# A change to a kernel

A Trainium2 kernel in raw Bass. Each change is traced through the code before it is run; then its result is given, and at the end why.

## The inputs

The reference program's inputs, by name, type and shape:

~~~text
x: float32 [8, 512, 256]
ctx_1024: float32 [8, 1024, 256]
mask_1x1xSxS2_bk1: bool [1, 1, 512, 1024]
L0_xattn_w_q: float32 [256, 1024]
L0_xattn_w_k: float32 [256, 1024]
L0_xattn_w_v: float32 [256, 1024]
L0_xattn_w_o: float32 [1024, 256]
L0_ffn_kernel: float32 [256, 256]
L0_ffn_bias: float32 [256]
L0_ffn_a: float32 [256, 16]
L0_ffn_b: float32 [16, 256]
~~~

## The kernel

This version passes the check below. Parts that the changes do not touch are left out, as marked.

~~~python
import concourse.bass as bass
from concourse import mybir
from contextlib import ExitStack
fp32 = mybir.dt.float32
fp16 = mybir.dt.float16
i32 = mybir.dt.int32
u8 = mybir.dt.uint8
ALU = mybir.AluOpType
ACT = mybir.ActivationFunctionType
AX = mybir.AxisListType
P = 128
EPS = 1e-5
# ... lines 13 to 19 left out
WS = 64.0
def xattn_ffn(nc, x, ctx_in, mask, w_q, w_k, w_v, w_o, kern, bias, lora_a, lora_b, out):
    B, S, D = x.shape
    K = ctx_in.shape[1]
    HD = w_q.shape[1]
    DH = 64
    H = HD // DH
    R = lora_a.shape[1]
    ST, KT, DT, HT = S // P, K // P, D // P, HD // P
    NG = H // GROUP
    PV_BEHIND, HALF_BUFS, TURN_BUFS = 3, 3, 4
# ... lines 31 to 40 left out
    with es:
        def sb(name, shape, dt=fp32):
            return es.enter_context(nc.sbuf_tensor(name, shape, dt))
        def sem(name):
            return es.enter_context(nc.semaphore(name))
        ident = sb("ident", [P, P])
# ... lines 47 to 56 left out
        bias_all = sb("bias_all", [P, D])
# ... lines 58 to 64 left out
        arena = sb("arena", [P, ARENA // 4])
# ... lines 66 to 68 left out
            def take(self, shape, dt=fp32):
                n = 1
                for s in shape:
                    n *= s
                words = n if dt in (fp32, i32) else n // 2
                a = arena[:, self.at:self.at + words]
                self.at += words
                assert self.at * 4 <= ARENA, self.at * 4
                if dt != fp32:
                    a = a.bitcast(dt)
                names = [f"a{i}" for i in range(len(shape))]
                if len(shape) == 1:
                    return a
                return a.rearrange(f"p ({' '.join(names)}) -> p {' '.join(names)}",
                                   **{m: s for m, s in zip(names[1:], shape[1:])})
# ... lines 84 to 89 left out
        g_x = g.take([ST, D])
        g_c = g.take([KT, D])
        g_xn = g.take([ST, D])
# ... lines 93 to 100 left out
        g_o = g.take([HD])
# ... lines 102 to 109 left out
        g_x1 = g.take([D])
        g_x1b = g.take([D])
        g_x2 = g.take([D])
        g_x2T = g.take([DT, P])
        g_y = g.take([2, D])
# ... lines 115 to 121 stand in the diff
        f_ffn_lo = f.take([DT, D], fp16)
        c_in = [f.take([2, D]) for _ in range(2)]
        x_in = f.take([ST, D])
        xn = f.take([ST, D])
        xT_hi = f.take([DT, S], fp16)
        xT_lo = f.take([DT, S], fp16)
        cT_hi = f.take([DT, 2, WINDOW], fp16)
        cT_lo = f.take([DT, 2, WINDOW], fp16)
        f_k = [f.take([2, HT, WINDOW], fp16) for _ in range(2)]
        v_hi = [f.take([H, DH + 1], fp16) for _ in range(2)]
        v_lo = [f.take([H, DH + 1], fp16) for _ in range(2)]
        vr = [f.take([H, DH + 1], fp16) for _ in range(2)]
        an = Layout()
        an.at = f.at
# ... lines 136 to 142 left out
        probs = [f.take([GROUP, WINDOW]) for _ in range(2)]
        p_half = [f.take([3, GROUP, P], fp16) for _ in range(HALF_BUFS)]
# ... lines 145 to 150 stand in the diff
        x1 = f.take([D])
        x1b = [f.take([D]) for _ in range(2)]
        x2 = f.take([D])
        x2T_hi = f.take([DT, P], fp16)
        x2T_lo = f.take([DT, P], fp16)
        spare = mask_u8.rearrange("p t k -> p (t k)").bitcast(fp32).rearrange("p (i d) -> p i d", d=D)
# ... lines 157 to 171 left out
        ps_a = es.enter_context(nc.psum_tensor("ps_a", [P, 2, 1024], fp32))
        gp_s = ps_a
        ps_b = [es.enter_context(nc.psum_tensor(f"ps_b{i}", [P, 512], fp32)) for i in range(4)]
# ... lines 175 to 179 left out
        p_lora, p_bias = ps_b[0], ps_a[:, 1, 512:1024]
        p_item = ps_b[1:4]
# ... lines 182 to 194 left out
        ffn_max_all = sem("ffn_max_all")
        aT_made = sem("aT_made")
# ... lines 197 to 202 stand in the diff
        g_ones = sem("g_ones")
        gx_loaded = sem("gx_loaded")
# ... lines 205 to 229 left out
        split_hi = sem("split_hi")
        split_lo = [sem(f"split_lo{i}") for i in range(4)]
        scaled = sem("scaled")
        ffn_split = sem("ffn_split")
        ffn_steps = sem("ffn_steps")
# ... lines 235 to 241 left out
        xn_made = sem("xn_made")
        item_made = sem("item_made")
        item_hi = sem("item_hi")
        item_done = sem("item_done")
# ... lines 246 to 273 left out
        for t in range(KT):
            for c in range(HD // 512):
# ... lines 276 to 280 left out
        def item_evacuation(eng, kind, i, j, src, copy, scale_copy):
# ... lines 282 to 291 left out
        NS = ST * NG
        NT = B * ST
        LAST = B * NS
        SLOTS = LAST + 3 * NG
        LANES = 3
        PROJ = [["c", "x0"], ["x1"], ["k0"], ["k1", "k2"],
                ["k3", "q0"], [], ["q1"], ["q2"],
                ["q3", "q4"], [], ["q5"], ["q6"],
# ... lines 300 to 306 stand in the diff
            late = [(name, k // NG - back) for name, back in LATE[k % NG] if 0 <= k // NG - back < NT]
            return proj, late
        items_at, hi_at = [len(ALL_PROJ)], [len(ALL_PROJ)]
        for k in range(SLOTS):
            proj, late = slot_items(k)
            assert len(proj) + len(late) <= LANES
            items_at.append(items_at[k] + len(proj) + len(late))
            hi_at.append(hi_at[k] + len(proj) + sum(name in SPLIT for name, _ in late))
        class Slot:
            def __init__(self, k):
                self.k = k
                self.u, self.batch, self.par = k % NS, k // NS, k // NS % 2
                self.t, self.g = self.u // NG, self.u % NG
                self.proj, self.late = slot_items(k)
                self.norm_ahead = k < LAST - 2 * NS
            def before(self):
                return Slot(self.k - 1)
            def bank(self, i):
                return (items_at[self.k] + i) % LANES
            def item(self, i, more=0):
                return items_at[self.k] + i + more
            def hi_item(self, i, more=0):
                return hi_at[self.k] + i + more
        class Start:
            k, batch, par, proj = -1, -1, 1, ALL_PROJ
            def item(self, i, more=0):
                return i + more
# ... lines 334 to 360 stand in the diff
            sp.dma_start(x_in, x_v[1]).then_inc(x_loaded, 16)
# ... lines 362 to 368 left out
            def slot(s):
                if s.k < LAST:
                    turn_probs(s.k)
                if s.u == 1 and s.norm_ahead:
                    sp.wait_ge(xn_made, ST * (s.batch + 2))
                    sp.dma_start(x_in, x_v[s.batch + 2]).then_inc(x_loaded, 16)
# ... lines 375 to 383 left out
            for k in range(SLOTS):
                slot(Slot(k))
            for i in range(2):
                sp.wait_ge(out_stored[i], 16 * (NT // 2 + 1))
        def fast_pool(pool):
# ... lines 389 to 394 left out
            def norm(n):
# ... lines 396 to 398 left out
                nc.gpsimd.tensor_tensor(ln_shift, ln_minus, ln_rstd, ALU.mult).then_inc(ln_rstd_made, 1)
            def rest_parts(i):
                return p_half[i][:, 2].rearrange("p e (c k) -> p e c k", c=P // REST)
            def split_probs(k):
# ... lines 403 to 413 left out
                nc.gpsimd.tensor_tensor(lo_main, main, hi_main, ALU.subtract)
                pool.wait_ge(p_hi_made, 2 * k + 2)
                nc.gpsimd.tensor_tensor(rests[:, :, 2, :], rest, rests[:, :, 0, :], ALU.subtract).then_inc(p_lo_made, 1)
# ... lines 417 to 423 stand in the diff
            def slot(s):
# ... lines 425 to 427 left out
                if s.g == 2 and 0 <= tile < NT:
                    pool.wait_ge(t_var_made, tile + 1)
                    nc.gpsimd.tensor_tensor(t_rstd, t_var, neg_half[:, 0:1], ALU.pow).then_inc(t_pow_made, 1)
                    pool.wait_ge(t_pow_made, tile + 1)
# ... lines 432 to 438 stand in the diff
            for k in range(SLOTS):
                slot(Slot(k))
        def fast_act(act):
            def item(s, i, name):
                par = 1 - s.par
                kind, j = name[0], int(name[1:] or 0)
                act.wait_ge(item_made, s.item(i, 1))
                bank = p_item[s.bank(i)]
                if kind == "c":
                    src = bank[:, :].rearrange("p (d t k) -> p d t k", d=DT, t=2)
                    nc.scalar.activation(cT_hi[:, :, :, 0:P], src, ACT.Copy)
                    ins = nc.scalar.activation(cT_hi[:, :, 0, P:WINDOW], src[:, :, 1, 0:REST], ACT.Copy)
                elif kind == "x":
                    ins = nc.scalar.activation(xT_hi[:, j, :], bank[:, :], ACT.Copy)
                elif kind == "k":
                    a, z = K_TILES * j, K_TILES * (j + 1)
                    ins = nc.scalar.activation(
                        f_k[par][:, 0, a:z, :],
                        bank[:, 0:(z - a) * WINDOW].rearrange("p (m k) -> p m k", m=z - a), ACT.Copy)
                elif kind == "v":
                    n = H // 2
                    ins = nc.scalar.activation(v_hi[par][:, n * j:n * (j + 1), 0:DH],
                                               bank[:, :].rearrange("p (h d) -> p h d", h=n), ACT.Copy,
                                               scale=span[:, KEEP:KEEP + 1])
                elif kind == "r":
                    n = H // 2
                    ins = nc.scalar.activation(vr[par][:, n * j:n * (j + 1), 0:DH],
                                               bank[:, :].rearrange("p (h d) -> p h d", h=n), ACT.Copy,
                                               scale=span[:, REST_KEEP:REST_KEEP + 1])
                else:
                    ins = nc.scalar.activation(f_q[par][:, 0, j, :], bank[:, :], ACT.Copy)
                ins.then_inc(item_hi, 1)
            def exps(k):
                act.wait_ge(max_made, k + 1)
                if k >= 2:
                    act.wait_ge(p_lo_made, k - 1)
                for h in range(GROUP):
                    ins = nc.scalar.activation(probs[k % 2][:, h, :],
                                               p_scores[k % 2][:, h % 2, h // 2 * WINDOW:(h // 2 + 1) * WINDOW],
                                               ACT.Exp, bias=neg_max[k % 2][:, h:h + 1], scale=F_EXP)
                ins.then_inc(exp_made, 1)
            def norm_apply(t, n):
                act.wait_ge(ln_rstd_made, n)
                nc.scalar.activation(xn[:, t, :], x_in[:, t, :], ACT.Identity, bias=ln_shift[:, t:t + 1],
                                     scale=ln_rstd[:, t:t + 1]).then_inc(xn_made, 1)
            def tail_item(s, i, name):
                act.wait_ge(item_made, s.item(i, 1))
                bank = p_item[s.bank(i)]
                if name == "n":
                    ins = nc.scalar.activation(x2T_hi.rearrange("p t q -> p (t q)"), bank[:, 0:D], ACT.Copy)
                else:
                    m = slice(HT // 2 * int(name[1]), HT // 2 * (int(name[1]) + 1))
                    ins = nc.scalar.activation(oT_hi[:, m, :].rearrange("p t q -> p (t q)"), bank[:, :], ACT.Copy)
# ... lines 492 to 504 stand in the diff
                for name, tile in s.late:
                    if name == "n":
                        act.wait_ge(t_rstd_made, tile + 1)
                        nc.scalar.activation(x2, x1, ACT.Identity, bias=t_shift[:, :], scale=t_rstd[:, :]) \
                            .then_inc(x2_made, 1)
                if s.k < LAST - 1:
                    exps(s.k + 1)
                for i, name in enumerate(s.proj):
                    item(s, i, name)
                for i, (name, _) in enumerate(s.late):
                    if name in SPLIT:
                        tail_item(s, len(s.proj) + i, name)
                if s.norm_ahead and s.u >= NS - ST:
                    norm_apply(s.u - (NS - ST), s.batch + 3)
            for k in range(SLOTS):
                slot(Slot(k))
        def fast_dve(dve):
            links = [0]
            def link(ins):
                links[0] += 1
                ins.then_inc(f_chain, 1)
                dve.wait_ge(f_chain, links[0])
# ... lines 527 to 541 left out
            def item(s, i, name):
                par = 1 - s.par
                kind, j = name[0], int(name[1:] or 0)
                dve.wait_ge(item_hi, s.hi_item(i, 1))
# ... lines 546 to 553 left out
                elif kind == "k":
                    a, z = K_TILES * j, K_TILES * (j + 1)
                    ins = nc.vector.tensor_tensor(
                        f_k[par][:, 1, a:z, :],
                        bank[:, 0:(z - a) * WINDOW].rearrange("p (m k) -> p m k", m=z - a),
                        f_k[par][:, 0, a:z, :], ALU.subtract)
                elif kind == "v":
                    n = H // 2
                    ins = nc.vector.scalar_tensor_tensor(
                        out=v_lo[par][:, n * j:n * (j + 1), 0:DH], in0=bank[:, :].rearrange("p (h d) -> p h d", h=n),
                        scalar=span[:, KEEP:KEEP + 1], in1=v_hi[par][:, n * j:n * (j + 1), 0:DH], op0=ALU.mult,
                        op1=ALU.subtract)
                elif kind == "r":
                    n, low = H // 2, slice(REST, 2 * REST)
                    ins = nc.vector.scalar_tensor_tensor(
                        out=vr[par][low, n * j:n * (j + 1), 0:DH],
                        in0=bank[low, :].rearrange("p (h d) -> p h d", h=n), scalar=span[low, REST_KEEP:REST_KEEP + 1],
                        in1=vr[par][low, n * j:n * (j + 1), 0:DH], op0=ALU.mult, op1=ALU.subtract)
                else:
                    ins = nc.vector.tensor_tensor(f_q[par][:, 1, j, :], bank[:, :], f_q[par][:, 0, j, :],
                                                  ALU.subtract)
                ins.then_inc(item_done, 1)
            def maxima(k):
                dve.wait_ge(scored, k + 1)
                link(nc.vector.tensor_reduce(
                    p_max[k % 2].rearrange("p (i e) -> p e i", e=2),
# ... lines 580 to 603 stand in the diff
                bank = p_item[s.bank(i)]
                if name in SPLIT:
                    split_before = sum(other in SPLIT for other, _ in s.late[:i - len(s.proj)])
                    dve.wait_ge(item_hi, s.hi_item(len(s.proj) + split_before, 1))
                else:
                    dve.wait_ge(item_made, s.item(i, 1))
                if name[0] == "o":
                    m = slice(HT // 2 * int(name[1]), HT // 2 * (int(name[1]) + 1))
                    nc.vector.tensor_tensor(oT_lo[:, m, :].rearrange("p t q -> p (t q)"), bank[:, :],
                                            oT_hi[:, m, :].rearrange("p t q -> p (t q)"), ALU.subtract) \
                        .then_inc(item_done, 1)
                elif name == "n":
                    nc.vector.tensor_tensor(x2T_lo.rearrange("p t q -> p (t q)"), bank[:, 0:D],
                                            x2T_hi.rearrange("p t q -> p (t q)"), ALU.subtract).then_inc(item_done, 1)
                elif name == "w":
# ... lines 619 to 621 left out
                    nc.vector.scalar_tensor_tensor(out=x1, in0=bank[:, 0:D], scalar=1.0 / (WS * WS),
                                                   in1=x_res[:, tile % 2], op0=ALU.mult, op1=ALU.add) \
                        .then_inc(item_done, 1)
                    dve.wait_ge(item_done, s.item(i, 1))
                    link(nc.vector.bn_stats(t_stats, x1))
                    nc.vector.memset(wait_slot[:, :], 0.0)
                    link(nc.vector.bn_aggr(t_mv, t_stats))
                    nc.vector.tensor_scalar(t_minus, t_mv[:, 0:1], -1.0, None, ALU.mult)
                    nc.vector.tensor_scalar(t_var, t_mv[:, 1:2], EPS, None, ALU.add).then_inc(t_var_made, 1)
                else:
                    dve.wait_ge(x1b_made, tile + 1)
                    dve.wait_ge(out_stored[tile % 2], 16 * (tile // 2 + 1))
                    nc.vector.tensor_tensor(y[:, tile % 2], bank[:, 0:D], x1b[tile % 2], ALU.add).then_inc(out_made, 1)
                    dve.wait_ge(out_made, tile + 1)
                    dve.sem_inc(item_done, 1)
            def slot(s):
# ... lines 638 to 666 left out
        def fast_pe(pe):
            def wt(i, half):
                return (w_hi, w_lo)[half][i].rearrange("p (t n) -> p t n", t=HT if i == 3 else DT)
            def halves(dst, terms, first=True, last=True):
                n = 3 * len(terms)
                for j, (a_hi, a_lo, b_hi, b_lo) in enumerate(terms):
                    for i, (a, c) in enumerate(((a_hi, b_hi), (a_hi, b_lo), (a_lo, b_hi))):
                        at = 3 * j + i
                        mm = nc.tensor.matmul(dst, a, c, start=(first and at == 0), stop=(last and at == n - 1))
                return mm
            def claim(s, i):
                if s.k >= 0 or i >= LANES:
                    pe.wait_ge(item_done, s.item(i, 1 - LANES))
                return p_item[s.bank(i)]
            def item(s, i, name):
                kind, j = name[0], int(name[1:] or 0)
                bank = claim(s, i)
                if kind == "c":
                    b = s.batch + 1
                    pe.wait_ge(gathered[b % 2], 32 * (b // 2 + 1))
                    for d in range(DT):
                        for part in range(2):
                            mm = nc.tensor.transpose(bank[:, (2 * d + part) * P:(2 * d + part + 1) * P],
                                                     c_in[b % 2][:, part, d * P:(d + 1) * P], ident[:, :])
                elif kind == "x":
                    pe.wait_ge(xn_made, ST * (s.batch + 2))
                    for t in range(ST):
                        mm = nc.tensor.transpose(bank[:, t * P:(t + 1) * P], xn[:, t, j * P:(j + 1) * P], ident[:, :])
                elif kind == "k":
                    a, z = K_TILES * j, K_TILES * (j + 1)
                    for m in range(a, z):
                        cols = slice(m * P, (m + 1) * P)
                        mm = halves(bank[:, (m - a) * WINDOW:(m - a + 1) * WINDOW],
                                    [(wt(1, 0)[:, d, cols], wt(1, 1)[:, d, cols], cT_hi[:, d, 0, :],
                                      cT_lo[:, d, 0, :]) for d in range(DT)])
                elif kind == "q":
                    cols = slice(j * P, (j + 1) * P)
                    mm = halves(bank[:, :], [(wt(0, 0)[:, d, cols], wt(0, 1)[:, d, cols], xT_hi[:, d, :],
                                              xT_lo[:, d, :]) for d in range(DT)])
                else:
                    part = 0 if kind == "v" else 1
                    cols = slice(j * 512, (j + 1) * 512)
                    mm = halves(bank[:, :], [(cT_hi[:, d, part, 0:P], cT_lo[:, d, part, 0:P], wt(2, 0)[:, d, cols],
                                              wt(2, 1)[:, d, cols]) for d in range(DT)])
                mm.then_inc(item_made, 1)
# ... lines 712 to 718 stand in the diff
                par, t, grp = k // NS % 2, k % NS // NG, k % NG
                if t == 0:
                    pe.wait_ge(item_done, queries_done(k // NS, grp))
                if k >= 2:
                    pe.wait_ge(exp_made, k - 1)
                for i in range(2):
                    m = 2 * grp + i
                    for q_half, k_half in ((0, 0), (0, 1), (1, 0)):
                        for e in range(2):
                            own = slice(e * DH, (e + 1) * DH)
                            mm = nc.tensor.matmul(p_scores[k % 2][:, e, i * WINDOW:(i + 1) * WINDOW],
                                                  f_q[par][own, q_half, m, t * P:(t + 1) * P],
                                                  f_k[par][own, k_half, m, :],
                                                  start=(q_half + k_half == 0), stop=(q_half == 1))
                mm.then_inc(scored, 1)
            def weighted_values(k):
                par, grp = k // NS % 2, k % NG
# ... lines 736 to 738 left out
                turn, cols = pT[k % TURN_BUFS], DH + 1
                for e in range(GROUP):
                    h, dst = grp * GROUP + e, p_out[:, e * cols:(e + 1) * cols]
                    halves(dst, [(turn[:, 0, e, :], turn[:, 1, e, :], v_hi[par][:, h, :], v_lo[par][:, h, :])],
                           last=False)
                    mm = nc.tensor.matmul(dst, turn[:, 2, e, :], vr[par][:, h, :], start=False, stop=True)
# ... lines 745 to 760 stand in the diff
                    pe.wait_ge(attn_made, NG * tile + (2 if name == "o0" else 4))
                    for m in range(HT // 2):
                        c = int(name[1]) * HT // 2 + m
# ... lines 764 to 769 stand in the diff
                elif name == "n":
                    pe.wait_ge(x2_made, tile + 1)
# ... lines 772 to 777 stand in the diff
                mm.then_inc(item_made, 1)
            def slot(s):
                if s.k < LAST - 2:
                    scores(s.k + 2)
                if 0 <= s.k - PV_BEHIND < LAST:
                    weighted_values(s.k - PV_BEHIND)
                for i, name in enumerate(s.proj):
                    item(s, i, name)
                for i, (name, tile) in enumerate(s.late):
                    tail_item(s, len(s.proj) + i, name, tile)
            for k in range(SLOTS):
                slot(Slot(k))
# ... lines 790 to 798 stand in the diff
            after_setup(sp)
# ... lines 800 to 807 left out
                    sp.dma_start(out_v[b, t], g_y[:, t % 2, :]).then_inc(y_stored[t % 2], 16)
# ... lines 809 to 815 stand in the diff
                pool.wait_ge(g_var, b * (ST + 1) + 1)
                nc.gpsimd.tensor_tensor(rstd[:, :], var_eps[:, :], neg_half[:, :], ALU.pow).then_inc(g_rstd, 1)
                for t in range(ST):
# ... lines 819 to 822 left out
                    nc.gpsimd.tensor_tensor(g_x1b[:, :], g_x1[:, :], bias_all[:, :], ALU.add).then_inc(g_x1b_made, 1)
        def general_act(act):
# ... lines 825 to 827 left out
            with act.Fori(0, B) as b:
                for n in range(1, NI, 2):
                    kind, i, j = ITEMS[n]
                    act.wait_ge(g_item_made, b * NI + (n + 1))
                    item_evacuation(act, kind, i, j, gp_t[1],
                                    lambda o, s: nc.scalar.activation(o, s, ACT.Copy),
                                    lambda o, s: nc.scalar.activation(o, s, ACT.Copy, scale=SCALE)) \
                        .then_inc(g_item_act, 1)
                for u in range(NU):
# ... lines 837 to 839 left out
                    act.wait_ge(g_probsT, b * NU + (u + 2))
# ... lines 841 to 846 stand in the diff
            nc.vector.tensor_copy(g_mask, mask_u8[:, :, :]).then_inc(g_setup, 1)
            dve.wait_ge(g_setup, 1)
            nc.vector.tensor_scalar(g_mask, g_mask, MASKED, None, ALU.mult).then_inc(g_setup, 1)
# ... lines 850 to 852 left out
            nc.vector.tensor_scalar(g_nan, g_nan, MASKED, 0.0, ALU.mult, ALU.mult).then_inc(g_setup, 1)
            dve.wait_ge(g_setup, 4)
            LINKS = ST + 1 + NU + ST * 2
            with dve.Fori(0, B) as b:
                chain[0] = 0
                base = b * LINKS
                def link(ins, apart=False):
                    chain[0] += 1
                    ins.then_inc(g_dve, 1)
                    dve.wait_ge(g_dve, base + chain[0])
                    if apart:
                        nc.vector.memset(wait_slot[:, :], 0.0)
# ... lines 865 to 873 left out
                for t in range(ST):
                    nc.vector.tensor_scalar(g_xn[:, t, :], g_x[:, t, :], mean_var[:, t, 0:1], rstd[:, t:t + 1],
                                            ALU.subtract, ALU.mult).then_inc(g_xn_made, 1)
# ... lines 877 to 882 left out
                def mask_scores(u):
# ... lines 884 to 890 left out
                    nc.vector.tensor_scalar(g_max[:, 1:2], g_max[:, 0:1], -1.0, None, ALU.mult).then_inc(g_masked, 1)
                def norm_heads(u):
# ... lines 893 to 897 left out
                    nc.vector.tensor_scalar(g_o[:, h * DH:(h + 1) * DH], gp_o[:, 0:DH], g_inv[:, :],
                                            g_nan[:, u // H:u // H + 1], ALU.mult, ALU.add).then_inc(g_o_made, 1)
                mask_scores(0)
                for u in range(NU):
# ... lines 902 to 907 left out
                    if u % H == H - 1:
# ... lines 909 to 923 left out
                        nc.vector.tensor_scalar(g_x2[:, :], g_x1[:, :], mean_var[:, 0, 0:1], rstd[:, 0:1],
                                                ALU.subtract, ALU.mult).then_inc(g_x2_made, 1)
# ... lines 926 to 934 left out
        def general_pe(pe):
# ... lines 936 to 945 left out
            with pe.Fori(0, B) as b:
# ... lines 947 to 977 left out
                def scores(u):
                    t, h = u // H, u % H
                    lo = DH * (h % 2)
                    for c in range(K // 512):
                        mm = nc.tensor.matmul(gp_s[:, u % 2, c * 512:(c + 1) * 512],
                                              g_qT[lo:lo + DH, h // 2, t * P:(t + 1) * P],
                                              g_kT[lo:lo + DH, h // 2, c * 512:(c + 1) * 512], start=True, stop=True)
                    mm.then_inc(g_scores, 1)
# ... lines 986 to 1032 left out
        def path(eng, fast, general):
            eng.wait_ge(setup_done, 1)
            with eng.If(eng.value_load(flag[0:1, 0:1], min_val=0, max_val=1)):
                fast(eng)
            with eng.Else():
                general(eng)
        @block.sync
        def _(sp):
            sp.dma_start(mask_u8[:, :, :], mask_v).then_inc(mask_loaded, 16)
            sp.dma_start(x_in, x_v[0]).then_inc(x_loaded, 16)
            for i in W_ORDER:
                sp.dma_start(raw_w[i].rearrange("p (t n) -> p t n", t=HT if i == 3 else DT),
# ... lines 1045 to 1047 left out
        def _(pool):
            nc.gpsimd.memset(ident[:, :], 0.0).then_inc(ident_made, 1)
            pool.wait_ge(ident_made, 1)
            nc.gpsimd.affine_select(out=ident[:, :], in_=ident[:, :], compare_op=ALU.not_equal, fill=1.0, base=0,
# ... lines 1052 to 1061 left out
            nc.gpsimd.iota(span[:, SLOT:SLOT + 1], pattern=[[0, 1]], base=0, channel_multiplier=1,
                           allow_small_or_imprecise_dtypes=True).then_inc(consts_made, 1)
# ... lines 1064 to 1070 stand in the diff
            act.dma_start(ffn_w[:, :, :], kern.rearrange("(t p) n -> p t n", p=P)).then_inc(ffn_loaded, 16)
            act.dma_start(a_sb[:, :, :], lora_a.rearrange("(t p) r -> p t r", p=P)).then_inc(ffn_loaded, 16)
            act.dma_start(b_sb[:, :], lora_b).then_inc(ffn_loaded, 16)
            act.dma_start(bias_row[:, :], bias.rearrange("(o n) -> o n", o=1)).then_inc(ffn_loaded, 16)
# ... lines 1075 to 1085 stand in the diff
            steps = [0]
            def link(ins):
                steps[0] += 1
                ins.then_inc(setup_dve, 1)
                dve.wait_ge(setup_dve, steps[0])
# ... lines 1091 to 1102 left out
            for t in range(ST):
                nc.vector.tensor_scalar(xn[:, t, :], x_in[:, t, :], ln_mv[:, t, 0:1], ln_rstd[:, t:t + 1],
                                        ALU.subtract, ALU.mult).then_inc(xn_made, 1)
# ... lines 1106 to 1111 left out
            link(nc.vector.tensor_scalar(penalty, masked, -8.0, None, ALU.mult))
            dve.wait_ge(ffn_loaded, 64)
            nc.vector.tensor_reduce(ffn_scale[:, 0:1], ffn_w[:, :, :].rearrange("p t n -> p (t n)"), AX.X, ALU.max,
                                    apply_absolute_value=True).then_inc(ffn_max_part, 1)
            dve.wait_ge(aT_made, 1)
# ... lines 1117 to 1122 stand in the diff
                                                op0=ALU.add, op1=ALU.max, accum_out=col(END)))
            link(nc.vector.tensor_scalar(col(FIRST), col(FIRST), -1.0, float(K), ALU.mult, ALU.add))
            link(nc.vector.tensor_scalar(col(T0), col(END), col(FIRST), float(WINDOW) - 0.5, ALU.subtract, ALU.is_lt))
            link(nc.vector.tensor_scalar(col(T1), col(FIRST), float(K) - 0.5, col(T0), ALU.is_lt, ALU.mult))
            link(nc.vector.tensor_scalar(col(T2), col(MIXED), 0.5, col(T1), ALU.is_lt, ALU.mult))
            link(nc.vector.tensor_copy(flag[:, :], col(T2)))
            nc.vector.tensor_scalar(col(FIRST), col(FIRST), float(K - 1), 0.0, ALU.min, ALU.max)
            link(nc.vector.tensor_scalar(col(T0), col(SLOT), 1.0 / REST, -0.5 * (REST - 1) / REST, ALU.mult,
                                         ALU.add))
            link(nc.vector.tensor_scalar(col(HEAD), col(T0), ROUND, ROUND, ALU.add, ALU.subtract))
            link(nc.vector.scalar_tensor_tensor(out=col(T0), in0=col(HEAD), scalar=-float(REST), in1=col(SLOT),
                                                op0=ALU.mult, op1=ALU.add))
# ... lines 1135 to 1137 left out
            for j in range(2):
                link(nc.vector.scalar_tensor_tensor(out=scratch, in0=key_no, scalar=col(SLOT + j), in1=counts,
                                                    op0=ALU.is_equal, op1=ALU.mult, accum_out=col(T2)))
                if j == 0:
                    link(nc.vector.tensor_copy(col(KEEP), col(T2)))
                else:
                    link(nc.vector.tensor_scalar(col(REST_KEEP), col(HEAD), 2.5, col(T2), ALU.is_lt, ALU.mult))
                    link(nc.vector.tensor_scalar(col(REST_ONE), col(HEAD), 1.0, col(REST_KEEP), ALU.not_equal, ALU.mult))
                link(nc.vector.tensor_scalar(col(T0), col(SLOT + j), col(FIRST), col(T2), ALU.subtract,
                                             ALU.mult))
                link(nc.vector.tensor_tensor(col(T1), col(T0), col(FIRST), ALU.add))
                link(nc.vector.tensor_scalar(key_rows[:, :, j], batch_row[:, :, j], col(T1), None, ALU.add))
# ... lines 1150 to 1155 stand in the diff
        @block.tensor
        def _(pe):
# ... lines 1158 to 1166 left out
            for d in range(DT):
                mm = nc.tensor.transpose(p_bias[0:R, d * P:(d + 1) * P], a_sb[:, d, :], ident[:, :])
            mm.then_inc(aT_made, 1)
            pe.wait_ge(aT_copied, 1)
            for d in range(DT):
                mm = nc.tensor.matmul(p_lora[:, d * D:(d + 1) * D], aT[:, d * P:(d + 1) * P], b_sb[:, :],
                                      start=True, stop=True)
            mm.then_inc(lora_made, 1)
            nc.tensor.matmul(p_bias[:, 0:D], ones_row[:, :], bias_row[:, :], start=True, stop=True) \
# ... lines 1176 to 1181 stand in the diff
            path(pe, fast_pe, general_pe)
_INS = ['x', 'ctx_1024', 'mask_1x1xSxS2_bk1', 'L0_xattn_w_q', 'L0_xattn_w_k', 'L0_xattn_w_v', 'L0_xattn_w_o',
        'L0_ffn_kernel', 'L0_ffn_bias', 'L0_ffn_a', 'L0_ffn_b']
_OUTS = [((8, 512, 256), 'float32')]
def kernel(**inputs):
# ... lines 1187 to 1196 left out
    for i, (shape, dtype) in enumerate(_OUTS):
# ... lines 1198 to 1203 left out
~~~

## The check

Each version is built for the chip and then run in the instruction-level simulator with its race detector on. The run must end, and the outputs must be finite and agree with the reference within bounds. A version can fail by a data race, a semaphore race, a deadlock, NaN or inf, wrong values, a read of memory that it has not written, or a refusal by the build. The simulator fills memory that was never written with NaN and refuses most reads of bytes that still belong to an earlier tile.

## Change 1, to the kernel above

~~~diff
--- before.py
+++ after.py
@@ -115,7 +115,9 @@
         f = Layout()
         f_q = [f.take([2, HT, S], fp16) for _ in range(2)]
         f_raw = Layout()
-        raw_w = [f_raw.take([DT * HD]) for _ in range(4)]
+        raw_q = f_raw.take([DT * HD])
+        f_raw.at = f.at // 2
+        raw_k, raw_v = f_raw.take([DT * HD]), f_raw.take([DT * HD])
         w_hi = [f.take([DT * HD], fp16) for _ in range(4)]
         w_lo = [f.take([DT * HD], fp16) for _ in range(4)]
         f_ffn_hi = f.take([DT, D], fp16)
@@ -145,6 +147,8 @@
         pT = [f.take([3, GROUP, P], fp16) for _ in range(TURN_BUFS)]
         neg_max = [f.take([GROUP]) for _ in range(2)]
         inv_sum = [f.take([GROUP]) for _ in range(2)]
+        f_raw.at = f.at
+        raw_w = [raw_q, raw_k, raw_v, f_raw.take([DT * HD])]
         attn = [f.take([HD]) for _ in range(2)]
         oT_hi = f.take([HT, P], fp16)
         oT_lo = f.take([HT, P], fp16)
@@ -197,6 +201,7 @@
         aT_copied = sem("aT_copied")
         lora_made = sem("lora_made")
         bias_made = sem("bias_made")
+        bias_copied = sem("bias_copied")
         setup_done = sem("setup_done")
         ffn_made = sem("ffn_made")
         g_setup = sem("g_setup")
@@ -300,7 +305,8 @@
                 ["q7", "v0"], [], ["v1"], ["r0", "r1"]]
         LATE = [[("n", 3)], [("w", 2)], [("f", 3), ("o0", 1)], [("o1", 1)]]
         K_TILES = 2
-        ALL_PROJ = [i for slot in PROJ for i in slot]
+        EARLY = ["x0", "x1", "q0", "q1", "q2"]
+        ALL_PROJ = EARLY + ["q3", "q4", "q5", "c", "q6", "k0", "k1", "q7", "k2", "k3", "v0", "v1", "r0", "r1"]
         SPLIT = ("o0", "o1", "n")
         def slot_items(k):
             proj = PROJ[k % NS] if k < LAST - NS else []
@@ -334,27 +340,31 @@
             hi_item = item
             def bank(self, i):
                 return i % LANES
-        W_ORDER = (1, 2, 0, 3)
+        W_ORDER = (0, 1, 2, 3)
+        SCALED_ORDER = (0, 2, 3)
         def split_low(eng, i):
-            eng.wait_ge(scaled, W_ORDER.index(i) + 1)
+            eng.wait_ge(scaled, SCALED_ORDER.index(i) + 1)
             eng.tensor_tensor(w_lo[i], raw_w[i], w_hi[i], ALU.subtract).then_inc(split_lo[i], 1)
-        def ffn_weights(dve):
-            steps = [0]
+        ffn_link = [0]
+        def ffn_grid(dve):
             def link(ins):
-                steps[0] += 1
+                ffn_link[0] += 1
                 ins.then_inc(ffn_steps, 1)
-                dve.wait_ge(ffn_steps, steps[0])
+                dve.wait_ge(ffn_steps, ffn_link[0])
             dve.wait_ge(ffn_max_all, 1)
             link(nc.vector.tensor_scalar(ffn_scale[:, 2:3], ffn_scale[:, 1:2], 1.0 / QMAX, None, ALU.mult))
             link(nc.vector.reciprocal(ffn_scale[:, 3:4], ffn_scale[:, 2:3]))
             link(nc.vector.tensor_scalar(ffn_t[:, :, :], ffn_w[:, :, :], ffn_scale[:, 3:4], ROUND, ALU.mult, ALU.add))
+        def ffn_weights(dve):
+            def link(ins):
+                ffn_link[0] += 1
+                ins.then_inc(ffn_steps, 1)
+                dve.wait_ge(ffn_steps, ffn_link[0])
             link(nc.vector.tensor_scalar(ffn_w[:, :, :], ffn_t[:, :, :], ROUND, QMAX, ALU.subtract, ALU.min))
             link(nc.vector.tensor_scalar(ffn_t[:, :, :], ffn_w[:, :, :], -8.0, ffn_scale[:, 2:3], ALU.max, ALU.mult))
             dve.wait_ge(lora_made, 1)
             link(nc.vector.tensor_tensor(ffn_w[:, :, :], ffn_t[:, :, :],
                                          p_lora[:, :].rearrange("p (t n) -> p t n", t=DT), ALU.add))
-            dve.wait_ge(bias_made, 1)
-            link(nc.vector.tensor_copy(bias_all[:, :], p_bias[:, 0:D]))
             dve.sem_inc(ffn_made, 1)
         def fast_sp(sp):
             sp.wait_ge(xn_made, ST)
@@ -417,7 +427,7 @@
             gather(0)
             for i in range(HALF_BUFS):
                 nc.gpsimd.memset(rest_parts(i)[:, :, 3, :], 0.0)
-            split_low(nc.gpsimd, 0)
+            split_low(nc.gpsimd, 2)
             gather(1)
             split_low(nc.gpsimd, 3)
             norm(2)
@@ -432,7 +442,7 @@
                     nc.gpsimd.tensor_tensor(t_shift, t_minus, t_rstd, ALU.mult).then_inc(t_rstd_made, 1)
                     nc.gpsimd.tensor_tensor(x1b[tile % 2], x1, bias_all[:, :], ALU.add).then_inc(x1b_made, 1)
                 if s.u == 1 and s.norm_ahead:
-                    pool.wait_ge(item_made, 1 if s.batch == 0 else items_at[s.k - 1 - NS] + 1)
+                    pool.wait_ge(item_made, ALL_PROJ.index("c") + 1 if s.batch == 0 else items_at[s.k - 1 - NS] + 1)
                     gather(s.batch + 2)
                 if s.u == 11 and s.norm_ahead:
                     norm(s.batch + 3)
@@ -492,13 +502,15 @@
                 ins.then_inc(item_hi, 1)
             s = Start()
             for i, name in enumerate(ALL_PROJ):
+                if name in EARLY:
+                    continue
                 item(s, i, name)
-                if name == "q1":
+                if name == "k1":
+                    exps(0)
+                if name == "v0":
                     for t in range(ST):
                         norm_apply(t, 2)
-                if name == "q5":
-                    exps(0)
-                if name == "v1":
+                if name == "r1":
                     act.wait_ge(ffn_made, 1)
                     nc.scalar.activation(f_ffn_hi, ffn_w[:, :, :], ACT.Copy).then_inc(split_hi, 1)
             def slot(s):
@@ -580,24 +592,30 @@
                     p_scores[k % 2][:, :, 0:2 * WINDOW].rearrange("p e (i k) -> p e i k", i=2), AX.X, ALU.max,
                     negate=True))
                 nc.vector.tensor_scalar(neg_max[k % 2], p_max[k % 2], F_EXP, None, ALU.mult).then_inc(max_made, 1)
-            split_low(nc.vector, 1)
             for i, name in enumerate(ALL_PROJ):
+                if name in EARLY[0:DT]:
+                    continue
+                if name == "q3":
+                    dve.wait_ge(split_hi, 2)
+                    nc.vector.scalar_tensor_tensor(out=w_lo[1], in0=raw_w[1], scalar=WS, in1=w_hi[1], op0=ALU.mult,
+                                                   op1=ALU.subtract).then_inc(split_lo[1], 1)
                 item(start, i, name)
-                if name == "k3":
+                if name == "q7":
                     for t in range(ST):
                         norm_stats(t, 32)
                     norm_var()
-                if name == "q2":
+                if name == "v0":
+                    ffn_grid(dve)
+                if name == "k3":
                     for par in range(2):
                         nc.vector.memset(v_lo[par][:, :, DH], 0.0)
                         nc.vector.tensor_scalar(v_hi[par][:, :, DH], ones_h[:, 0:H], span[:, KEEP:KEEP + 1], None, ALU.mult)
                         ins = nc.vector.tensor_scalar(vr[par][:, :, DH], ones_h[:, 0:H],
                                                       span[:, REST_ONE:REST_ONE + 1], None, ALU.mult)
                     ins.then_inc(keep_made, 1)
-                if name == "q5":
+                if name == "k1":
                     maxima(0)
-                if name == "q7":
-                    ffn_weights(dve)
+            ffn_weights(dve)
             dve.wait_ge(split_hi, 5)
             nc.vector.tensor_tensor(f_ffn_lo, ffn_w[:, :, :], f_ffn_hi, ALU.subtract).then_inc(ffn_split, 1)
             def tail_item(s, i, name, tile):
@@ -712,7 +730,7 @@
             def queries_done(batch, grp):
                 last = f"q{2 * grp + 1}"
                 if batch == 0:
-                    return ALL_PROJ.index(last) + 1
+                    return max(ALL_PROJ.index(last), ALL_PROJ.index(f"k{grp}")) + 1
                 u = next(u for u in range(NS) if last in PROJ[u])
                 return Slot((batch - 1) * NS + u).item(PROJ[u].index(last), 1)
             def scores(k):
@@ -745,16 +763,19 @@
                 mm.then_inc(pv_made, 1)
             start = Start()
             for i, name in enumerate(ALL_PROJ):
-                if name in ("k0", "v0", "q0"):
-                    pe.wait_ge(split_lo[{"k0": 1, "v0": 2, "q0": 0}[name]], 1)
+                if name in EARLY:
+                    continue
+                if name in ("k0", "v0"):
+                    pe.wait_ge(split_lo[{"k0": 1, "v0": 2}[name]], 1)
+                if name == "k0":
+                    pe.wait_ge(item_done, ALL_PROJ.index("c") + 1)
                 item(start, i, name)
-                if name == "q5":
+                if name == "k1":
                     scores(0)
-            pe.wait_ge(ffn_made, 1)
-            scores(1)
+                if name == "k2":
+                    pe.wait_ge(bias_copied, 1)
+                    scores(1)
             pe.wait_ge(keep_made, 1)
-            pe.wait_ge(split_lo[3], 1)
-            pe.wait_ge(ffn_split, 1)
             def tail_item(s, i, name, tile):
                 bank = claim(s, i)
                 if name[0] == "o":
@@ -764,6 +785,8 @@
                         mm = nc.tensor.transpose(bank[:, m * P:(m + 1) * P],
                                                  attn[tile % 2][:, c * P:(c + 1) * P], ident[:, :])
                 elif name == "w":
+                    if tile == 0:
+                        pe.wait_ge(split_lo[3], 1)
                     pe.wait_ge(item_done, items_at[s.k - 1])
                     mm = halves(bank[:, 0:D], [(oT_hi[:, m, :], oT_lo[:, m, :], wt(3, 0)[:, m, :],
                                                 wt(3, 1)[:, m, :]) for m in range(HT)])
@@ -772,6 +795,8 @@
                     for d in range(DT):
                         mm = nc.tensor.transpose(bank[:, d * P:(d + 1) * P], x2[:, d * P:(d + 1) * P], ident[:, :])
                 else:
+                    if tile == 0:
+                        pe.wait_ge(ffn_split, 1)
                     pe.wait_ge(item_done, items_at[s.k - 1])
                     mm = halves(bank[:, 0:D], [(x2T_hi[:, d, :], x2T_lo[:, d, :], f_ffn_hi[:, d, :],
                                                 f_ffn_lo[:, d, :]) for d in range(DT)])
@@ -790,9 +815,10 @@
         def after_setup(eng):
             for i in range(4):
                 eng.wait_ge(raw_loaded[i], 16)
-            eng.wait_ge(scaled, 4)
+            eng.wait_ge(split_hi, 4)
+            eng.wait_ge(scaled, len(SCALED_ORDER))
             eng.wait_ge(split_lo[0], 1)
-            eng.wait_ge(split_lo[2], 1)
+            eng.wait_ge(item_hi, len(EARLY))
             eng.wait_ge(ffn_made, 1)
             eng.wait_ge(xn_made, ST)
         def general_sp(sp):
@@ -809,7 +835,6 @@
             for i in range(2):
                 sp.wait_ge(y_stored[i], 16 * (B * ST // 2 + 1))
         def general_pool(pool):
-            split_low(nc.gpsimd, 0)
             after_setup(pool)
             nc.gpsimd.memset(g_v[:, :, :, DH:DH + 1], 1.0).then_inc(g_ones, 1)
             with pool.Fori(0, B) as b:
@@ -841,6 +866,7 @@
                     nc.scalar.activation(g_pT[:, KT // 2:KT, :].rearrange("p t q -> p (t q)"), gp_t[1][:, :],
                                          ACT.Copy).then_inc(g_pT_act, 1)
         def general_dve(dve):
+            ffn_grid(dve)
             ffn_weights(dve)
             after_setup(dve)
             chain = [0]
@@ -1064,7 +1090,7 @@
             pool.wait_ge(consts_made, 7)
             pool.wait_ge(ln_var_made, 1)
             nc.gpsimd.tensor_tensor(ln_rstd, ln_var, neg_half[:, :], ALU.pow).then_inc(ln_rstd_made, 1)
-            split_low(nc.gpsimd, 2)
+            split_low(nc.gpsimd, 0)
             path(pool, fast_pool, general_pool)
         @block.scalar
         def _(act):
@@ -1075,11 +1101,25 @@
             act.wait_ge(mask_loaded, 16)
             for t in range(ST - 1, ST):
                 nc.scalar.activation(mask_h[:, t, :], mask_u8[:, t, :], ACT.Copy).then_inc(mask_cast, 1)
-            for n, i in enumerate(W_ORDER):
+            def high(i):
                 act.wait_ge(raw_loaded[i], 16)
                 nc.scalar.activation(w_hi[i], raw_w[i], ACT.Copy, scale=WS).then_inc(split_hi, 1)
-                act.wait_ge(split_hi, n + 1)
+            def rescale(i):
+                act.wait_ge(split_hi, W_ORDER.index(i) + 1)
                 nc.scalar.activation(raw_w[i], raw_w[i], ACT.Copy, scale=WS).then_inc(scaled, 1)
+            high(0)
+            rescale(0)
+            for j in range(DT):
+                act.wait_ge(item_made, j + 1)
+                nc.scalar.activation(xT_hi[:, j, :], p_item[j][:, :], ACT.Copy).then_inc(item_hi, 1)
+            high(1)
+            high(2)
+            rescale(2)
+            for j in range(len(EARLY) - DT):
+                act.wait_ge(item_made, DT + j + 1)
+                nc.scalar.activation(f_q[0][:, 0, j, :], p_item[(DT + j) % LANES][:, :], ACT.Copy).then_inc(item_hi, 1)
+            high(3)
+            rescale(3)
             path(act, fast_act, general_act)
         @block.vector
         def _(dve):
@@ -1117,6 +1157,10 @@
             nc.vector.tensor_copy(aT[:, :], p_bias[0:R, 0:D]).then_inc(aT_copied, 1)
             link(nc.vector.scalar_tensor_tensor(out=scratch, in0=masked, scalar=0.5, in1=counts, op0=ALU.is_gt,
                                                 op1=ALU.mult, accum_out=col(MIXED)))
+            for j in range(DT):
+                dve.wait_ge(item_hi, j + 1)
+                nc.vector.tensor_tensor(xT_lo[:, j, :], p_item[j][:, :], xT_hi[:, j, :], ALU.subtract) \
+                    .then_inc(item_done, 1)
             link(nc.vector.tensor_tensor_reduce(out=scratch, in0=penalty, in1=key_left, scale=1.0, scalar=LOWEST,
                                                 op0=ALU.add, op1=ALU.max, accum_out=col(FIRST)))
             link(nc.vector.tensor_tensor_reduce(out=scratch, in0=penalty, in1=key_no, scale=1.0, scalar=LOWEST,
@@ -1150,6 +1194,8 @@
             dve.sem_inc(setup_done, 1)
             dve.wait_ge(ffn_max_turned, 1)
             nc.vector.tensor_reduce(ffn_scale[0:1, 1:2], p_max_row, AX.X, ALU.max).then_inc(ffn_max_row, 1)
+            dve.wait_ge(bias_made, 1)
+            nc.vector.tensor_copy(bias_all[:, :], p_bias[:, 0:D]).then_inc(bias_copied, 1)
             dve.wait_ge(ffn_max_spread, 1)
             nc.vector.tensor_copy(ffn_scale[:, 1:2], p_max_all).then_inc(ffn_max_all, 1)
             path(dve, fast_dve, general_dve)
@@ -1176,6 +1222,21 @@
                 .then_inc(bias_made, 1)
             pe.wait_ge(ffn_max_part, 1)
             nc.tensor.transpose(p_max_row, ffn_scale[:, 0:1], ident[:, :]).then_inc(ffn_max_turned, 1)
+            w_q_hi, w_q_lo = (w[0].rearrange("p (t n) -> p t n", t=DT) for w in (w_hi, w_lo))
+            pe.wait_ge(xn_made, ST)
+            for j in range(DT):
+                for t in range(ST):
+                    mm = nc.tensor.transpose(p_item[j][:, t * P:(t + 1) * P], xn[:, t, j * P:(j + 1) * P], ident[:, :])
+                mm.then_inc(item_made, 1)
+            pe.wait_ge(split_lo[0], 1)
+            pe.wait_ge(item_done, DT)
+            for j in range(len(EARLY) - DT):
+                cols = slice(j * P, (j + 1) * P)
+                for d in range(DT):
+                    for i, (w, x_half) in enumerate(((w_q_hi, xT_hi), (w_q_hi, xT_lo), (w_q_lo, xT_hi))):
+                        mm = nc.tensor.matmul(p_item[(DT + j) % LANES][:, :], w[:, d, cols], x_half[:, d, :],
+                                              start=(d == 0 and i == 0), stop=(d == DT - 1 and i == 2))
+                mm.then_inc(item_made, 1)
             pe.wait_ge(ffn_max_row, 1)
             nc.tensor.matmul(p_max_all, ones_row[:, :], ffn_scale[0:1, 1:2], start=True, stop=True) \
                 .then_inc(ffn_max_spread, 1)
~~~

### Trace

1. Hunks in order.
 - Layout: `raw_q` at word 0, `raw_k`, `raw_v` from `f.at // 2`, fourth raw buffer where `attn` begins.
 - New `bias_copied`.
 - `EARLY` and a new `ALL_PROJ`.
 - `W_ORDER`, `SCALED_ORDER`; `ffn_weights` split in two, its bias copy gone.
 - Pool: `split_low` 0 moves to setup and 2 to the fast path; gather threshold changed.
 - ACT, DVE, PE start loops: skips, moved `exps`, `maxima`, `norm_*`, keep columns, ffn work; `w_lo[1]` made on DVE.
 - PE: the `ffn_made`, `split_lo[3]`, `ffn_split` waits move or go.
 - `after_setup`, general Pool and general DVE adjusted.
 - Setup: x0, x1, q0 to q2 run on PE and ACT, x0 and x1 on DVE too; the bias copy moves before the `ffn_max_spread` wait.

2. Sizes. D=256, S=512, and `q0`..`q7` give HT=8, HD=1024, DT=2, ST=4, NG=4, NS=16. One `f_q` is 2·8·512 fp16 = 4096 words, so `f.at` is 8192 and half is 4096. `raw_q` is words 0..2047, the hi half of `f_q[0]`. `raw_k` and `raw_v` are 4096..8191, all of `f_q[1]`. `raw_w[3]` takes 2048 words, exactly the two `attn` rows.

3. Do early q results overwrite a live `raw_q`? ACT writes `f_q[0][:, 0, j, :]` after `item_made` 3, 4, 5. PE issues those matmuls only after `pe.wait_ge(split_lo[0], 1)`, and Pool's subtract is the last reader. The lo half, words 2048..4095, holds no raw weight now. Closed.

4. `f_q[1]` is first written by batch 1's q0 in slot 4. By then PE has passed `split_lo[1]` (k0) and `split_lo[2]` (v0), so both raws are spent.

5. Scaling counts. ACT runs high 0, rescale 0, high 1, high 2, rescale 2, high 3, rescale 3. `split_low(2)` waits for `scaled` 2, `split_low(3)` for 3, and rescale(2) for `split_hi` 3; all match. `w_lo[1]` waits for `split_hi` 2 and computes raw·64 − hi, legal with an immediate scalar and one SBUF stream each. Raw 1 is never rescaled, so it is not scaled twice.

6. Is `attn` written while Pool still reads `raw_w[3]`? Pool runs `split_low(3)` before its slot loop, so `p_lo_made` from `split_probs(0)` comes after it. `attn` of group 0 needs `weighted_values(0)`, which needs turned probabilities. Lines 736-738 are left out, but `turn_probs` has no other source for the low halves. PE reads `w_lo[3]` only after the tile 0 wait in "w".

7. Does the fourth raw buffer meet the `an` scratch? `an` begins at the end of `vr`. With WINDOW=160, before `raw_w[3]` come probs 1280, p_half 2304, pT 3072 and 16 more words, 6672 at least. Lines 136-142 are left out; six rows (masked, penalty, key_left, key_no, counts, scratch), if of K words each, would be 6144. Whether more lives there cannot be read.

8. Setup deadlock? PE: bias, row maximum transpose, wait `xn_made` 4, x0 to bank 0, x1 to bank 1, wait `split_lo[0]`, `item_done` 2. ACT supplies `item_hi` 1, 2 after rescale(0); DVE supplies `item_done` 1, 2 after MIXED, its earlier waits on PE being fed by earlier PE work. Then PE waits `ffn_max_row`, which DVE reaches without needing q. ACT takes `item_made` 3 to 5. No cycle.

9. Start indices: x0=0, x1=1, q0..q2=2..4, q3=5, q4=6, q5=7, c=8, q6=9, k0=10, k1=11, q7=12, k2=13, k3=14, v0=15, v1=16, r0=17, r1=18; 19 items, as before. DVE starts at q0, waiting `item_hi` 3. PE q3 waits `item_done` 3, freeing bank 2. k0's claim gives 8, so the added wait for 9 covers `cT_lo`. scores(0) waits 11 and follows k1; DVE finishes k0 without it. maxima(0) follows DVE's k1, exps(0) follows ACT's k1. scores(1) after k2 waits 12. DVE can always supply these. The last, r1, waits 16, before ffn work. ACT then waits `ffn_made`, which DVE gives after its own r1.

10. Removed PE wait: can PE write ps_b[0] while DVE still adds `p_lora`? The bank of `p_out` is left out; suppose it is this one. weighted_values(0) is in slot 3. In slot 2, k0 is item 22 and claims `item_done` 20, which is slot 0's c on DVE, after `ffn_weights` and `f_ffn_lo` on DVE's FIFO queue. Ordered.

11. scores(0), scores(1) over setup PSUM: their `item_done` 11 and 12 come from DVE after the bias and `p_max_all` copies. The `bias_copied` wait is covered twice.

12. The bias copy now runs after `ffn_max_row` fires, and PE's `p_max_all` matmul waits for just that. Nothing orders these two. The PSUM page of the Trainium skill says a PE write and a DVE read of one bank and quadrant collide even at disjoint columns. `p_bias` is `ps_a[:, 1, 512:1024]`; the definition of `p_max_all` is left out. It is a fault only if that bank is shared, which no printed line shows.

13. x0 and x1 over `p_max_row`, written just before? It too is undefined here. `masked` has 1024 columns, so if it lies in PSUM as fp32 it cannot fit a 512-column ps_b tensor.

14. `xn` is rewritten by ACT after v0; ACT itself waited `item_made` 2, so PE's transposes are done. `ln_rstd_made` 2 comes from Pool norm(2), after DVE's q7 statistics. gather(2) waits `item_made` 9, the c transposes, so `c_in[0]` is free.

15. Keep columns now follow k3. PE's v0 claims `item_done` 13 only, so ACT may write `v_hi[..., 0:DH]` while DVE writes `[..., DH]`. The bytes are disjoint: stride 65, column 64 against 0..63. `keep_made` still gates all PV reads.

16. General path: `after_setup` waits `split_hi` 4, `scaled` 3, `split_lo[0]`, `item_hi` 5, `ffn_made`. ACT's fifth follows the q2 matmul, so every PE read of the arena in setup has ended; DVE's `xT_lo` writes precede `ffn_made`. Nothing there awaits a split that is only in the fast path.

17. Weighing. Printed lines show every moved read covered. What remains rests on unseen placements: the bank of `p_max_all` against the bias copy (step 12), then `an` (step 7). The riskiest new access is `raw_w[3]` in `attn`, closed by Pool's order before `p_lo_made`. The forecast is a pass, with a bank conflict as the likeliest failure.

Verdict before the run: it passes the check (chance of passing: 70 in 100).

### Result

The version passed the check.

## Why change 1 passed

A near version failed with a data race:

~~~text
RaceCondition: Single-core race (core 0)
READ(arena) without proper synchronization with prior op WRITE(arena) which is Activation instruction #21, but this READ is only synchronized with Activation instructions through #20.
Prior Instruction I-2072 : ACT Activation wait:S[item_made]>=9 out=[dt.float16@arena_set+41984:[[95232, 128], [160, 4], [1, 128]]] in=[dt.float32@ps_b3_set:[[512, 128], [1, 512]], 0, 1, 0] func=ActivationFunctionType.Copy 
[cut]
~~~

From that version to this one:

~~~diff
--- before.py
+++ after.py
@@ -768,4 +768,6 @@
                 if name in ("k0", "v0"):
                     pe.wait_ge(split_lo[{"k0": 1, "v0": 2}[name]], 1)
+                if name == "k0":
+                    pe.wait_ge(item_done, ALL_PROJ.index("c") + 1)
                 item(start, i, name)
                 if name == "k1":
~~~

The fragile place is the distance between "c" and "k0". In the old start list, which began "c", "x0", "x1", "k0", k0 was item 3. The `claim` wait, `item_done` at least `s.item(i, 1 - LANES)`, was therefore 1, and that was c's own completion. Reusing the bank ordered the data as a side effect.

In the new list c is item 8, q6 is item 9 and k0 is item 10. The claim now gives 10 + 1 - 3 = 8, which ends at q5. `pe.wait_ge(item_done, ALL_PROJ.index("c") + 1)` raises it to 9. DVE posts that ninth increment only after `dve.wait_ge(item_hi, s.hi_item(i, 1))`, so ACT's c copies are complete too.

The near version lacks only this wait. Its message names an ACT Copy that waits `item_made` >= 9 and reads `ps_b3`. Item 8 uses bank 8 % 3 = 2, which is `ps_b[3]`, and the output pattern of 4 by 128 at step 160 fits `cT_hi[:, :, :, 0:P]`. The reader is cut; it is likely k0's matmul on `cT_hi`. The rule, that a reader on another engine must be synchronized with the producer's completion, here by a semaphore wait, comes from the message and the code.

The trace in hindsight. The forecast was right. Step 9 decided it: "k0's claim gives 8, so the added wait for 9 covers `cT_lo`". The same wait covers `cT_hi`, the likely array of the message.

Step 17 ranked `raw_w[3]` in `attn` as riskiest, while the only run fault lay at k0.

Steps 6, 7, 10, 12 and 13 rested on left-out lines or a supposition. The passing run reports no conflict from the bias copy beside the `p_max_all` matmul (step 12) and none from the `an` scratch (step 7). Where those buffers lie stays unprinted, and whether the chip would collide there is not run.

To carry over. When a list of items that rotate through a few banks is reordered, recount for each consumer whether the bank-reuse wait still reaches its producer. Here, once c stood two places before k0 instead of three, k0 needed its own wait.
